# A change to a kernel

A Trainium2 kernel in raw Bass. Each change is traced through the code before it is run; then its result is given, and at the end why.

## The inputs

From the reference program:

~~~python
kernel_name = 'mk_prb_d4_jaxref_r8_78a222'
~~~

The reference program's inputs, by name, type and shape:

~~~text
L0_attn_x: float32 [2, 1024, 128]
L0_attn_Wq: float32 [128, 128]
L0_attn_bq: float32 [128]
L0_attn_Wdown: float32 [128, 32]
L0_attn_bdown: float32 [32]
L0_attn_Wup: float32 [32, 256]
L0_attn_bup: float32 [256]
L0_attn_Wout: float32 [128, 128]
L0_attn_bout: float32 [128]
L0_ffn_Ws: float32 [128, 8]
L0_ffn_bs: float32 [8]
L0_ffn_Wg: float32 [8, 128, 344]
L0_ffn_Wu: float32 [8, 128, 344]
L0_ffn_Wd: float32 [8, 344, 128]
L1_attn_W_in: float32 [128, 512]
L1_attn_conv_k: float32 [4, 128, 256]
L1_attn_conv_b: float32 [256]
L1_attn_W_x: float32 [256, 96]
L1_attn_W_dt: float32 [64, 256]
L1_attn_b_dt: float32 [256]
L1_attn_A_log: float32 [256, 16]
L1_attn_D: float32 [256]
L1_attn_W_out: float32 [256, 128]
L1_ffn_Wg: float32 [128, 16]
L1_ffn_w1: float32 [16, 128, 512]
L1_ffn_w2: float32 [16, 512, 128]
L2_attn_W_qkv: float32 [128, 384]
L2_attn_b_qkv: float32 [384]
L2_attn_W_proj: float32 [128, 128]
L2_attn_b_proj: float32 [128]
L2_ffn_gate_w: float32 [32, 128]
L2_ffn_w1: float32 [32, 128, 96]
L2_ffn_w3: float32 [32, 128, 96]
L2_ffn_w2: float32 [32, 96, 128]
L2_ffn_e_bias: float32 [32]
L3_attn_w_q: float32 [128, 1024]
L3_attn_w_k: float32 [128, 1024]
L3_attn_w_v: float32 [128, 1024]
L3_attn_w_o: float32 [1024, 128]
L3_ffn_hasher_w: float32 [32, 128]
L3_ffn_keys: float32 [32, 32]
L3_ffn_values_down: float32 [32, 128, 32]
L3_ffn_values_up: float32 [32, 32, 128]
L3_ffn_scale: float32 [1]
~~~

## The kernel

This version passes the check below. Parts that the changes do not touch are left out, as marked.

~~~python
from contextlib import ExitStack
import numpy as np
import concourse.bass as bass
from concourse import mybir
F32 = mybir.dt.float32
BF16 = mybir.dt.bfloat16
U32 = mybir.dt.uint32
ALU = mybir.AluOpType
ACT = mybir.ActivationFunctionType
AX = mybir.AxisListType
P = 128
D = 128
B = 2
T = 1024
NT = B * T
TILES = NT // P
CH = 512
NCH = NT // CH
# ... lines 19 to 22 left out
    def __init__(self, sem, base=0):
        self.sem, self.base, self.n = sem, base, 0
# ... lines 25 to 39 left out
    s.sb = lambda name, shape, dt=F32: s.ctx.enter_context(nc.sbuf_tensor(name + tag, shape, dt))
    def sem(name):
        handle = s.ctx.enter_context(nc.semaphore(name + tag))
        if g is not None:
            g.used.append(handle)
        return handle
    s.sem = sem
# ... lines 47 to 58 left out
def setup(nc, g, A):
    s = open_scope(nc, g)
    with s.ctx:
        loaded = s.sem("setup_loaded")
        copied = s.sem("setup_copied")
        block = s.ctx.enter_context(nc.Block())
        @block.sync
        def _(sp):
            sp.dma_start(g.x[:], A["x"].rearrange("(i p) d -> p i d", p=P)).then_inc(loaded, 16)
            sp.dma_start(g.ident[:], A["ident"]).then_inc(loaded, 16)
            sp.wait_ge(loaded, 32)
        @block.vector
        def _(dve):
            dve.wait_ge(loaded, 32)
            nc.vector.tensor_copy(g.identb[:], g.ident[:]).then_inc(copied, 1)
            dve.wait_ge(copied, 1)
def residual_norm(nc, g, first, last):
    s = open_scope(nc, g)
    ps = g.ps
    with s.ctx:
# ... lines 79 to 139 left out
        def _(act):
# ... lines 141 to 144 left out
            for q in range(1, 4, 2):
                act.wait_ge(xturned, q + 1)
                nc.scalar.copy(g.xnT[:, q * CH:(q + 1) * CH], ps[:, 4 + q, :]).then_inc(xcopied, 1)
# ... lines 148 to 158 left out
def head_mixing(nc, g, s, W):
    QB, KB = 6, 7
    ps = g.ps
# ... lines 162 to 205 left out
    outc = s.sem("hm_out_copied")
# ... lines 207 to 213 left out
    def scalar(act, i, step, late):
        if (step, late) in ((0, False), (1, False)):
            e = step
            act.wait_ge(projd, i * 2 + e)
            nc.scalar.copy(xs[:, e, :], g.xnT[:, bass.ds((i * 2 + e) * P, P)]).then_inc(staged, 1)
# ... lines 219 to 222 left out
        if (step, late) in ((4, True), (6, True)):
# ... lines 224 to 227 left out
            nc.scalar.activation(prob[:, e], less[:, e], ACT.Exp, scale=scale).then_inc(expd, 1)
        if (step, late) in ((9, False), (10, False)):
            e = step - 9
            act.wait_ge(turned, i * 2 + e + 1)
            nc.scalar.copy(oT[:, e, :], ps[:, KB, 0:P]).then_inc(tcopied, 1)
        if (step, late) in ((9, True), (10, True)):
            e = step - 9
            act.wait_ge(outd, i * 2 + e + 1)
            nc.scalar.activation(g.branchT[:, bass.ds((i * 2 + e) * P, P)], ps[:, QB, 384:512], ACT.Identity,
                                 bias=bout[:]).then_inc(outc, 1)
    def tensor(pe, i, step, late):
        if (step, late) in ((0, False), (1, True)):
# ... lines 240 to 242 left out
            if e == 0:
                pe.wait_ge(outc, i * 2)
# ... lines 245 to 251 left out
        if (step, late) in ((9, False), (10, False)):
            e = step - 9
            pe.wait_ge(normd, i * 2 + e + 1)
            nc.tensor.transpose(ps[:, KB, 0:P], norm[:, e, :], g.ident[:]).then_inc(turned, 1)
        if (step, late) in ((9, True), (10, True)):
            e = step - 9
            pe.wait_ge(tcopied, i * 2 + e + 1)
            pe.wait_ge(outc, i * 2 + e)
# ... lines 260 to 269 left out
    def gpsimd(pool):
        pool.wait_ge(loaded, ALL)
        with pool.Fori(0, TILES // 2) as i:
            for e in range(2):
# ... lines 274 to 290 left out
                pool.sem_inc(multp, 1)
# ... lines 292 to 300 left out
    def vector(dve, i, step, late):
# ... lines 302 to 320 left out
        for e in range(2):
# ... lines 322 to 334 left out
            if (step, late) == (8 + 2 * e, False):
                dve.wait_ge(vec, n + 3)
                dve.wait_ge(turned, i * 2)
                nc.vector.tensor_tensor(norm[:, e, :].rearrange("p (h d) -> p h d", d=HD), mixed[:, e],
                                        inv[:, e, :, None].to_broadcast([P, HEADS, HD]), ALU.mult).then_inc(normd, 1)
# ... lines 340 to 347 left out
def stage_heads(sp, nc, qk, Q, K, n, landed):
    b, h0 = n // 4, (n % 4) * 4
    for dst, which, terms in ((Q, 0, SPLIT_Q), (K, 1, SPLIT_K)):
        src = qk[which].rearrange("s (h j) n -> s j h n", j=HD)
        for t, part in enumerate(terms):
            sp.dma_start(dst[HD * t:HD * (t + 1), :, :],
                         src[part][:, bass.ds(h0, 4), bass.ds(b * T, T)]).then_inc(landed, 16)
def project_qkv(nc, g, qk, Vp, Q, K, landed, W, qscale):
    s = open_scope(nc, g)
    ps = g.ps
    with s.ctx:
# ... lines 359 to 378 left out
        def _(sp):
# ... lines 380 to 388 left out
            for j in range(2):
                sp.wait_ge(stored[j], 16 * NCH)
# ... lines 391 to 411 left out
        def _(act):
            with act.Fori(0, NCH) as c:
                for j in range(2):
                    act.wait_ge(wholed, c * 2 + (j + 1))
                    act.wait_ge(stored[j], c * 16)
                    nc.scalar.copy(parts[:, j, 0, :], whole[:, j, :]).then_inc(hi_done, 1)
                for j in range(2):
                    act.wait_ge(rest_done, c * 2 + (j + 1))
                    nc.scalar.copy(parts[:, j, 1, :], rest[:, j, :]).then_inc(mid_done, 1)
        @block.vector
        def _(dve):
# ... lines 423 to 427 left out
            with dve.Fori(0, NCH) as c:
                for j in range(2):
                    dve.wait_ge(product, c * 2 + (j + 1))
                    dve.wait_ge(lo_done, c * 2)
                    nc.vector.tensor_scalar(whole[:, j, :], ps[:, j, :], bias[:, j:j + 1], qscale if j == 0 else 1.0,
                                            ALU.add, ALU.mult).then_inc(wholed, 1)
# ... lines 434 to 439 left out
def column_softmax_attention(nc, g, qk, Vp, Q, K, landed, W, outT):
    s = open_scope(nc, g)
    ps = g.ps
    AV = 6
    UN = KT * QUAD
    RING = 3
    PR = 8
    with s.ctx:
# ... lines 448 to 479 left out
        def _(pool):
            pool.sem_inc(vd, VDL)
# ... lines 482 to 486 left out
            def divide(n, e):
                for jt in range(KT):
# ... lines 489 to 491 left out
                    nc.gpsimd.tensor_tensor(vdiv[:, jt % 2, :, 0:HD], V[e][:, jt],
                                            inv[:, jt % 2, :, None].to_broadcast([P, QUAD, HD]), ALU.mult).then_inc(vd, 1)
# ... lines 494 to 504 left out
        def _(pe):
            def scores(n, e, rnd, u):
# ... lines 507 to 511 left out
                bank = 2 * (u % RING)
# ... lines 513 to 544 left out
            pe.sem_inc(av, AVL)
# ... lines 546 to 555 left out
        def _(act):
            def exp(n, u):
# ... lines 558 to 561 left out
                bank = 2 * (u % RING)
# ... lines 563 to 565 left out
            def step(n, more):
# ... lines 567 to 572 left out
                nc.scalar.copy(dst, ps[:, AV:AV + 2, :].rearrange("p b n -> p (b n)")).then_inc(oc, 1)
            act.sem_inc(ex, EXL)
# ... lines 575 to 581 left out
        def _(dve):
# ... lines 583 to 589 left out
            def largest(n, u):
# ... lines 591 to 594 left out
                bank = 2 * (u % RING)
# ... lines 596 to 613 left out
def route(nc, g, W, combT, experts, top, kind, prefetch, meanwhile=None):
    s = open_scope(nc, g)
    ps = g.ps
    E = experts
    with s.ctx:
# ... lines 619 to 645 left out
        copied = s.sem("rt_copied")
# ... lines 647 to 663 left out
        def _(pe):
            pe.wait_ge(loaded, ALL)
            if kind == "keys":
                for c in range(NCH):
                    nc.tensor.matmul(ps[0:32, 1 + c, :], wh[:], g.xnT[:, c * CH:(c + 1) * CH], start=True, stop=True).then_inc(hashed, 1)
                pe.wait_ge(hcopied, NCH)
# ... lines 670 to 682 left out
        def _(act):
            if kind == "keys":
                for c in range(NCH):
                    act.wait_ge(hashed, c + 1)
                    nc.scalar.copy(hT[:, c * CH:(c + 1) * CH], ps[0:32, 1 + c, :]).then_inc(hcopied, 1)
# ... lines 688 to 690 left out
            else:
                act.wait_ge(ve, 2 + TILES)
                nc.scalar.activation(val[:], rest[:], ACT.Exp).then_inc(activ, 1)
# ... lines 694 to 696 left out
            for c in range(NCH):
                act.wait_ge(turned, c + 1)
                nc.scalar.copy(combT[0:3 * E, c * CH:(c + 1) * CH], ps[0:3 * E, 4 + c, :]).then_inc(copied, 1)
            act.wait_ge(copied, NCH)
        @block.vector
        def _(dve):
            done = Count(ve)
            wide = lambda t, k: t[:, :, k:k + 1].to_broadcast([P, TILES, E])
# ... lines 705 to 743 left out
            if kind == "keys":
                done.inc(nc.vector.tensor_scalar(inv[:], inv[:], scale[:, 0:1], None, ALU.mult))
                done.wait(dve)
            done.inc(nc.vector.tensor_tensor(val[:], pick[:], inv[:, :, None].to_broadcast([P, TILES, E]), ALU.mult))
# ... lines 748 to 755 left out
def gated_experts(nc, g, W, experts, hidden, top, kind, gated=True, add=False, add_xn=False, beside=None, meanwhile=None):
# ... lines 757 to 759 left out
    ps = g.ps
    GB, UB, CB, OB = 0, 2, 4, 5
    with s.ctx:
        combT = s.sb("combT", [P, NT], BF16)
        wg = s.sb("wg", [P, FT, P])
        wu = s.sb("wu", [P, FT, P]) if gated else None
# ... lines 766 to 770 left out
        todo = [("wg", wg), ("wd", wd), ("sel", sel)] + ([("wu", wu)] if gated else [])
# ... lines 772 to 776 left out
        route(nc, g, W, combT, experts, top, kind, load_weights, meanwhile)
# ... lines 778 to 786 left out
        summed = s.sem("ge_out_summed")
# ... lines 788 to 803 left out
        def _(pe):
            if side:
                pe.wait_ge(side.loaded, side.all_loaded)
            with pe.Fori(0, NCH) as c:
                where = bass.ds(c * CH, CH)
# ... lines 809 to 814 left out
                for f in range(FT):
# ... lines 816 to 822 left out
                    if gated:
                        nc.tensor.matmul(ps[:, UB + f % 2, :], wu[:, f, :], g.xnT[:, where], start=True, stop=True)
                    pe.wait_ge(hidd, n + f)
                    nc.tensor.matmul(ps[:, CB, :], sel[:, f, :], combT[:, where], start=True, stop=True).then_inc(up, 1)
# ... lines 827 to 832 left out
        def _(act):
            if side:
                act.wait_ge(side.loaded, side.all_loaded)
            with act.Fori(0, NCH) as c:
                n = c * FT
                for f in range(FT):
# ... lines 839 to 841 left out
                    act.wait_ge(gud if gated else hidd, n + (f - 1) if f >= 2 else n)
# ... lines 843 to 846 left out
        def _(dve):
            if side:
                dve.wait_ge(side.loaded, side.all_loaded)
            with dve.Fori(0, NCH) as c:
                n = c * FT
                where = bass.ds(c * CH, CH)
                for f in range(FT):
# ... lines 854 to 859 left out
                    if gated:
                        nc.vector.tensor_tensor(gu[:, f % 2, :], act_g[:, f % 2, :], ps[:, UB + f % 2, :], ALU.mult).then_inc(gud, 1)
                        dve.wait_ge(gud, n + (f + 1))
                    nc.vector.tensor_tensor(hid[:, f % 2, :], (gu if gated else act_g)[:, f % 2, :], ps[:, CB, :],
                                            ALU.mult).then_inc(hidd, 1)
# ... lines 865 to 869 left out
                if add or side:
                    nc.vector.tensor_tensor(g.branchT[:, where], g.branchT[:, where], ps[:, OB, :], ALU.add).then_inc(stored, 1)
                else:
                    nc.vector.tensor_copy(g.branchT[:, where], ps[:, OB, :]).then_inc(stored, 1)
                if add_xn:
                    dve.wait_ge(stored, c + 1)
                    nc.vector.tensor_tensor(g.branchT[:, where], g.branchT[:, where], g.xnT[:, where], ALU.add).then_inc(summed, 1)
            dve.wait_ge(stored, NCH)
            if add_xn:
                dve.wait_ge(summed, NCH)
DI, NS, DTR, TAPS = 256, 16, 64, 4
G = DI // P
PADT = T + TAPS - 1
DT_MIN, DT_MAX = 0.001, 0.1
# ... lines 884 to 890 stand in the diff
    with s.ctx:
        win, convk, convb, wxdt, wxbc, wdt, bdt = (t.weights[n] for n in ("win", "convk", "convb", "wxdt", "wxbc", "wdt", "bdt"))
        xs = s.sb("xs", [P, G, B * PADT])
        dtraw = s.sb("dtraw", [DTR, 2, CH])
        rest = s.sb("rest", [96, 2, CH])
        mid = s.sb("mid", [96, 2, CH], BF16)
        loaded, ALL = t.loaded, 16 * len(t.weights)
        cleared = s.sem("si_cleared")
        xsd, xsc = s.sem("si_xs"), s.sem("si_xs_copied")
        resd, resc = s.sem("si_res"), s.sem("si_res_silu")
        cvd, cvc = s.sem("si_conv"), s.sem("si_u")
# ... lines 902 to 915 stand in the diff
        @block.tensor
        def _(pe):
            pe.wait_ge(loaded, ALL)
            pe.wait_ge(cleared, 1)
            with pe.Fori(0, NCH) as c:
                here = bass.ds(c * CH, CH)
                pe.wait_ge(xsc, c)
                for k in range(G):
                    mm = nc.tensor.matmul(ps[:, XS + k, :], win[:, k, :], g.xnT[:, here], start=True, stop=True)
                mm.then_inc(xsd, 1)
                pe.wait_ge(dpc, c)
                for k in range(G):
                    mm = nc.tensor.matmul(ps[:, RES + k, :], win[:, G + k, :], g.xnT[:, here], start=True, stop=True)
                mm.then_inc(resd, 1)
                pe.wait_ge(xsc, c + 1)
                pe.wait_ge(cvc, c)
                for k in range(G):
                    for tap in range(TAPS):
                        mm = nc.tensor.matmul(ps[:, CV + k, :], convk[:, k, tap, :], xs[:, k, at(c, tap)],
                                              start=(tap == 0), stop=(tap == TAPS - 1))
# ... lines 936 to 941 stand in the diff
                for k in range(G):
                    mm = nc.tensor.matmul(ps[0:96, BCB, :], wxbc[:, k, :], t.uT[:, k, here], start=(k == 0), stop=(k == G - 1))
                mm.then_inc(prd, 1)
                pe.wait_ge(dtc, c + 1)
                pe.wait_ge(resc, c + 1)
                for k in range(G):
                    mm = nc.tensor.matmul(ps[:, RES + k, :], wdt[:, k, :], dtraw[:, 0, :], start=True, stop=True)
                mm.then_inc(dpd, 1)
# ... lines 950 to 957 stand in the diff
                nc.scalar.activation(t.uT[:, 0, here], ps[:, CV, :], ACT.Silu, bias=convb[:, 0:1])
                nc.scalar.activation(t.uT[:, 1, here], ps[:, CV + 1, :], ACT.Silu, bias=convb[:, 1:2]).then_inc(cvc, 1)
# ... lines 960 to 965 stand in the diff
            nc.gpsimd.memset(xs[:], 0.0).then_inc(cleared, 1)
            pool.wait_ge(table_cleared, 16 * ES)
            for i in range(TILES):
                nc.gpsimd.indirect_dma_start(dispatch, bass.IndirectOffsetOnAxis(ap=r.scatter[:, i:i + 1], axis=0),
                                             g.xn[:, i, :], None).then_inc(sent, 16)
            pool.wait_ge(sent, 16 * TILES)
        @block.vector
        def _(dve):
            dve.wait_ge(loaded, ALL)
            with dve.Fori(0, NCH) as c:
                here = bass.ds(c * CH, CH)
# ... lines 977 to 980 left out
                nc.vector.tensor_copy(t.bc[:, here], ps[0:96, BCB, :]).then_inc(bcs, 1)
                dve.wait_ge(bcs, n + 1)
                nc.vector.tensor_tensor(rest[:, 0, :], ps[0:96, BCB, :], t.bc[:, here], ALU.subtract).then_inc(bcs, 1)
                dve.wait_ge(bcs, n + 2)
                nc.vector.tensor_copy(mid[:, 0, :], rest[:, 0, :]).then_inc(bcs, 1)
                dve.wait_ge(bcs, n + 3)
                nc.vector.tensor_copy(t.bc[32:64, here], mid[32:64, 0, :]).then_inc(bcs, 1)
                nc.vector.tensor_tensor(t.bc[64:96, here], rest[64:96, 0, :], mid[64:96, 0, :], ALU.subtract).then_inc(bcs, 1)
                dve.wait_ge(dpd, c + 1)
# ... lines 990 to 1003 stand in the diff
        zero = s.sb("zero", [P, CH], BF16)
        skip = read[:, 0]
        gated = t.du
# ... lines 1007 to 1014 stand in the diff
        readd = s.sem("ss_read")
        summed = s.sem("ss_summed")
        ycopied = s.sem("ss_y_copied")
        gatedd = s.sem("ss_gated")
# ... lines 1019 to 1029 stand in the diff
            pe.sem_inc(summed, 1)
            pe.wait_ge(zeroed, 1)
# ... lines 1032 to 1068 stand in the diff
        def _(act):
            for b in range(B):
                with act.Fori(0, NS // 2) as i:
# ... lines 1072 to 1102 stand in the diff
                                                 bass.IndirectOffsetOnAxis(ap=r.gather[:, i:i + 1], axis=0)).then_inc(got, 16)
        @block.vector
        def _(dve):
            dve.sem_inc(scand, G)
            dve.sem_inc(readd, G)
            nc.vector.memset(zero[:], 0.0).then_inc(zeroed, 1)
            for b in range(B):
                with dve.Fori(0, NS // 2) as i:
# ... lines 1111 to 1126 stand in the diff
                    nc.vector.scalar_tensor_tensor(skip[:, k, :], t.uT[:, k, here], t.Dskip[:, k:k + 1],
                                                   ps[:, Y + 2 * k:Y + 2 * k + 2, :].rearrange("p b n -> p (b n)"),
                                                   ALU.mult, ALU.add).then_inc(ycopied, 1)
                dve.wait_ge(ycopied, (b + 1) * G)
                for k in range(G):
                    nc.vector.tensor_tensor(gated[:, k, here], skip[:, k, :], t.sres[:, k, here], ALU.mult).then_inc(gatedd, 1)
            dve.wait_ge(gatedd, B * G)
            dve.wait_ge(got, 16 * TILES)
            for i in range(TILES):
# ... lines 1136 to 1142 stand in the diff
        t.weights = {n: s.sb(n, list(W[n].shape), BF16 if n == "seln" else F32)
                     for n in ("win", "convk", "convb", "wxdt", "wxbc", "wdt", "bdt", "alog", "seln", "D")}
        t.alog, t.seln, t.Dskip = t.weights["alog"], t.weights["seln"], t.weights["D"]
        t.loaded = s.sem("si_loaded")
        def load_weights(sp):
            for n, d in t.weights.items():
                sp.dma_start(d[:], W[n]).then_inc(t.loaded, 16)
        r.factor = s.sb("factor", [P, TILES])
        r.gather = s.sb("gather", [P, TILES], U32)
        r.scatter = s.sb("scatter", [P, TILES], U32)
        switch_route(nc, g, W, r, load_weights)
        t.sres = s.sb("sres", [P, G, NT])
        t.uT = s.sb("uT", [P, G, NT])
        t.delta = s.sb("delta", [P, G, NT])
# ... lines 1157 to 1165 stand in the diff
    with s.ctx:
        wr = s.sb("wr", [P, ES])
        iota = s.sb("iota", [P, ES])
        tri = s.sb("tri", [P, P], BF16)
        ones = s.sb("ones", [P, P], BF16)
# ... lines 1171 to 1213 left out
        def _(act):
            act.wait_ge(expd, 1)
            nc.scalar.activation(ex[:], less[:], ACT.Exp).then_inc(expd, 1)
            act.wait_ge(expd, 2)
        @block.vector
        def _(dve):
# ... lines 1220 to 1223 left out
            wide = lambda a: a[:, :, None].to_broadcast([P, TILES, ES])
# ... lines 1225 to 1235 left out
            then(nc.vector.tensor_tensor(hot[:], iota[:, None, :].to_broadcast([P, TILES, ES]), wide(idxf), ALU.is_equal))
# ... lines 1237 to 1242 left out
            then(nc.vector.tensor_tensor_scan(upto[:].rearrange("p e i -> p (e i)"), restart[:].rearrange("p e i -> p (e i)"),
                                              tot[:].rearrange("p e i -> p (e i)"), 0.0, ALU.mult, ALU.add))
# ... lines 1245 to 1247 left out
            then(nc.vector.tensor_tensor(place[:], place[:], hot[:], ALU.mult))
            then(nc.vector.tensor_reduce(loc[:], place[:], AX.X, ALU.add))
            then(nc.vector.tensor_scalar(valid[:], loc[:], CAP + 0.5, None, ALU.is_lt))
            then(nc.vector.tensor_tensor(r.factor[:], total[:], valid[:], ALU.mult))
            then(nc.vector.tensor_scalar(loc[:], loc[:], float(CAP), -1.0, ALU.min, ALU.add))
            then(nc.vector.scalar_tensor_tensor(row[:, 0], idxf[:], float(CAP), loc[:], ALU.mult, ALU.add))
            then(nc.vector.tensor_tensor(row[:, 1], row[:, 0], token[:], ALU.subtract))
            then(nc.vector.tensor_tensor(row[:, 2], row[:, 1], valid[:], ALU.mult))
# ... lines 1256 to 1258 left out
def switch_experts(nc, g, W, t, dispatch, expert_out):
    s = open_scope(nc, g)
    ps = g.ps
    HB, OB, TB = 0, 2, 4
    with s.ctx:
# ... lines 1264 to 1280 left out
        def _(sp):
            sp.dma_start(rows[:], dispatch[0:DUMP, :].rearrange("(e p) d -> p e d", p=P)).then_inc(rowsl, 16)
# ... lines 1283 to 1285 left out
            def store(n, e):
                sp.wait_ge(oc, n + 1)
                sp.dma_start(expert_out[bass.ds(n * CAP, CAP), :], eo[:, e % 2, :]).then_inc(os_[e % 2], 16)
            with sp.Fori(0, ES // SLOTS - 1) as i:
                for e in range(SLOTS):
                    sp.wait_ge(od, i * SLOTS + (e + 1))
                    nxt = bass.ds(i * SLOTS + (e + SLOTS), 1)
# ... lines 1293 to 1328 left out
        def _(act):
            nc.scalar.activation(t.delta[:], t.delta[:], ACT.Exp).then_inc(expd, 1)
            nc.scalar.activation(t.A[:], t.alog[:], ACT.Exp).then_inc(expd, 1)
            act.wait_ge(expd, 2)
            nc.scalar.activation(t.delta[:], t.delta[:], ACT.Ln, bias=1.0).then_inc(lnd, 1)
# ... lines 1334 to 1339 left out
        def _(dve):
# ... lines 1341 to 1344 left out
            nc.vector.tensor_scalar(t.delta[:], t.delta[:], DT_MIN, DT_MAX, ALU.max, ALU.min).then_inc(clipd, 1)
            nc.vector.tensor_scalar(t.A[:], t.A[:], -1.0, None, ALU.mult).then_inc(clipd, 1)
            dve.wait_ge(clipd, 2)
            nc.vector.tensor_tensor(t.du[:], t.delta[:], t.uT[:], ALU.mult).then_inc(dud, 1)
# ... lines 1349 to 1360 left out
HALF = KT // 2
# ... lines 1362 to 1366 left out
def dilated_attention(nc, g, W, outT):
    s = open_scope(nc, g)
    ps = g.ps
    PB, TB, OB = 2, 4, 6
    WIDE = 3 * P
    UN = 2 * KT
    with s.ctx:
# ... lines 1374 to 1393 left out
        copied = s.sem("da_copied")
# ... lines 1395 to 1417 left out
        def _(sp):
            sp.dma_start(w[:], W["wqkv"][0]).then_inc(wloaded, 16)
            sp.dma_start(mask[:], W["mask"]).then_inc(const, 16)
            with sp.Fori(0, PAIRS - 1) as hp:
                sp.wait_ge(projected, hp * 2 * NPROJ + 2 * NPROJ)
                sp.dma_start(w[:], W["wqkv"][bass.ds(hp + 1, 1)].rearrange("a p s n -> (a p) s n")).then_inc(wloaded, 16)
# ... lines 1424 to 1426 left out
        def _(pe):
            def project(n, b, j, bank):
                which, c = PROJ[j]
                if j == 0:
                    pe.wait_ge(wloaded, (n // B) * 16 + 16)
# ... lines 1432 to 1442 left out
            def scores(n, b, qt, h):
                u = 2 * qt + h
                if qt == 0:
                    pe.wait_ge(copied, n * NPROJ + NPROJ)
# ... lines 1447 to 1454 left out
            def turn(n, b, qt, h):
# ... lines 1456 to 1459 left out
                for k in range(width(qt) // P):
                    bank, at = (TB, 0) if k == 0 else (TB + 1, k - 1)
                    mm = nc.tensor.transpose(ps[:, bank, at * P:(at + 1) * P], probs[qt % 2][h][:, k * P:(k + 1) * P], g.ident[:])
                mm.then_inc(tr, 1)
            def weigh(n, b, qt):
                pe.wait_ge(ev_dve, n * UN + (2 * qt + 2))
                pe.wait_ge(ev_act, n * UN + (2 * qt + 2))
                half = qt // HALF
# ... lines 1468 to 1482 left out
            def slot(n, b, i, more):
# ... lines 1484 to 1490 left out
                if more:
                    for j in IN_SLOT[i]:
                        pe.wait_ge(copied, (n + 1) * NPROJ + max(j - 1, 0))
# ... lines 1494 to 1512 left out
        def _(act):
            def copy_projected(n, b, j, bank):
# ... lines 1515 to 1517 left out
                if which == "q":
# ... lines 1519 to 1521 left out
                    nc.scalar.activation(Q[b][1][rows, c * CH:(c + 1) * CH], ps[rows, bank, :], ACT.Copy,
                                         scale=HEAD3 ** -0.5).then_inc(copied, 1)
                elif which == "v":
                    nc.scalar.copy(V[b][:, 4 * c:4 * c + 4, :], ps[:, bank, :].rearrange("p (k d) -> p k d", d=P)).then_inc(copied, 1)
# ... lines 1526 to 1532 left out
            def copy_turned(n, b, qt, h):
# ... lines 1534 to 1537 left out
                nc.scalar.copy(farT[h][:, c0:c1, :, qt, :], src).then_inc(ev_act, 1)
            def copy_out(n, b, half):
                act.wait_ge(av, n * KT + 4 * (half + 1))
                dst = outT[:, bass.ds(n // B, 1), b * T + half * CH:b * T + (half + 1) * CH].rearrange("p a n -> p (a n)")
                nc.scalar.copy(dst, ps[:, OB + half, :]).then_inc(oc, 1)
# ... lines 1543 to 1557 left out
            act.wait_ge(cleared, 2 * B + 2)
# ... lines 1559 to 1563 left out
            with act.Fori(0, PAIRS - 1) as hp:
                for i in range(2, B * KT + 2):
                    slot(hp * B + i // KT, i // KT % B, i % KT, True)
            for i in range(2, B * KT):
                slot((PAIRS - 1) * B + i // KT, i // KT, i % KT, i < KT)
            end = B * PAIRS - 1
# ... lines 1570 to 1572 left out
            act.wait_ge(oc, 2 * B * PAIRS)
        @block.gpsimd
        def _(pool):
            for b in range(B):
# ... lines 1577 to 1581 left out
        def _(dve):
            def copy_projected(n, b, j, bank):
                which, c = PROJ[j]
                dve.wait_ge(projected, n * NPROJ + (j + 1))
                dve.wait_ge(copied, n * NPROJ + j)
                if which == "k":
                    nc.vector.tensor_copy(K[b][:, c * CH:(c + 1) * CH], ps[:, bank, :]).then_inc(copied, 1)
                else:
                    nc.vector.tensor_copy(VR[b][:, c], ps[:, bank, :].rearrange("p (r d) -> p r d", d=P)).then_inc(copied, 1)
            def largest(n, b, qt, h):
# ... lines 1592 to 1596 left out
                nc.vector.tensor_scalar(negmax[:, u:u + 1], mx[:, u:u + 1], -1.0, None, ALU.mult).then_inc(mxd, 1)
# ... lines 1598 to 1602 left out
            def divide(n, b, qt, h):
# ... lines 1604 to 1607 left out
                nc.vector.tensor_scalar(p[:, 0:m], p[:, 0:m], inv[:, u:u + 1], None, ALU.mult).then_inc(divd, 1)
# ... lines 1609 to 1639 left out
            with dve.Fori(0, PAIRS - 1) as hp:
                for i in range(2, B * KT + 2):
                    slot(hp * B + i // KT, i // KT % B, i % KT, True)
            for i in range(2, B * KT):
                slot((PAIRS - 1) * B + i // KT, i // KT, i % KT, i < KT)
            end = B * PAIRS - 1
# ... lines 1646 to 1649 left out
def output_projection(nc, g, s, W, outT, terms, by_residue=False):
    OPB, OPN = 1, 3
    ps = g.ps
    wo = s.sb("op_weights", [P, terms, P])
# ... lines 1654 to 1658 left out
    def sync(sp):
        sp.dma_start(wo[:], W["wout"]).then_inc(loaded, 16)
        if bo:
            sp.dma_start(bo[:], W["bout"]).then_inc(loaded, 16)
    def tensor(pe):
        pe.wait_ge(loaded, ALL)
        for c in range(NCH):
            if c >= OPN:
                pe.wait_ge(stored, c - OPN + 1)
            for q in range(terms):
                mm = nc.tensor.matmul(ps[:, OPB + c % OPN, :], wo[:, q, :], outT[:, q, c * CH:(c + 1) * CH],
                                      start=(q == 0), stop=(q == terms - 1))
            mm.then_inc(product, 1)
    def scalar(act):
        act.wait_ge(loaded, ALL)
        for c in range(NCH):
            act.wait_ge(product, c + 1)
            dst, src = g.branchT[:, c * CH:(c + 1) * CH], ps[:, OPB + c % OPN, :]
# ... lines 1677 to 1681 left out
            else:
                nc.scalar.copy(dst, src).then_inc(stored, 1)
        act.wait_ge(stored, NCH)
# ... lines 1685 to 1687 left out
def program(nc, A, out, scratch, layers=(0, 1, 2, 3)):
    g = open_scope(nc)
    with g.ctx:
        g.x = g.sb("x", [P, TILES, D])
        g.xn = g.sb("xn", [P, TILES, D])
        g.xnT = g.sb("xnT", [P, NT])
        g.branchT = g.sb("branchT", [P, NT])
# ... lines 1695 to 1700 stand in the diff
                clear_semaphores(nc, g.used)
            residual_norm(nc, g, first=(n == 0), last=False)
            LAYERS[layer](nc, g, A, scratch)
        residual_norm(nc, g, first=False, last=True)
        finish(nc, g, out)
def weights(A, layer):
    return {k[3:]: v for k, v in A.items() if k.startswith(f"L{layer}_")}
def layer0(nc, g, A, scratch):
# ... lines 1709 to 1715 stand in the diff
    with s.ctx:
        outT = s.sb("outT", [P, HEADS // QUAD, NT])
        ss = open_scope(nc, g)
        with ss.ctx:
            Vp = ss.sb("Vp", [P, TILES, P])
# ... lines 1721 to 1723 left out
            project_qkv(nc, g, scratch["qk"], Vp, Q, K, landed, W, float(HD) ** -0.5)
            column_softmax_attention(nc, g, scratch["qk"], Vp, Q, K, landed, W, outT)
        projection = output_projection(nc, g, s, W, outT, HEADS // QUAD)
        gated_experts(nc, g, W, experts=32, hidden=96, top=4, kind="sigmoid", add=True, meanwhile=projection)
def layer3(nc, g, A, scratch):
    W = weights(A, 3)
    s = open_scope(nc, g)
    with s.ctx:
        outT = s.sb("outT3", [P, PAIRS, NT])
        dilated_attention(nc, g, W, outT)
        projection = output_projection(nc, g, s, W, outT, PAIRS, by_residue=True)
        gated_experts(nc, g, W, experts=32, hidden=32, top=4, kind="keys", gated=False, add=True, add_xn=True,
                      meanwhile=projection)
LAYERS = {0: layer0, 1: layer1, 2: layer2, 3: layer3}
def _layouts(i):
    f, bf = np.float32, np.dtype("bfloat16")
    A = {"x": i["L0_attn_x"].reshape(NT, D), "ident": np.eye(P, dtype=f)}
# ... lines 1741 to 1759 left out
    half = lambda v: v.reshape(G, P).T
    wx = i["L1_attn_W_x"].reshape(G, P, DTR + 2 * NS).transpose(1, 0, 2)
    A["L1_win"] = i["L1_attn_W_in"].reshape(D, 4, P)
    A["L1_convk"] = i["L1_attn_conv_k"].reshape(TAPS, P, G, P).transpose(1, 2, 0, 3)
    A["L1_convb"] = half(i["L1_attn_conv_b"])
# ... lines 1765 to 1767 left out
    A["L1_bdt"] = half(i["L1_attn_b_dt"])
    A["L1_alog"] = i["L1_attn_A_log"].reshape(G, P, NS).transpose(1, 0, 2)
    A["L1_D"] = half(i["L1_attn_D"])
    A["L1_wo"] = i["L1_attn_W_out"].reshape(G, P, D).transpose(1, 0, 2)
    A["L1_seln"] = np.broadcast_to(np.concatenate([np.eye(2 * NS)] * 3)[:, :, None], (96, 2 * NS, P)).astype(bf)
# ... lines 1773 to 1776 left out
    A["L1_token"] = (DUMP + np.arange(NT)).reshape(TILES, P).T.astype(f)
# ... lines 1778 to 1827 left out
    A["L3_wkeys"] = i["L3_ffn_keys"].T
    A["L3_scale"] = np.broadcast_to(i["L3_ffn_scale"], (P, 1))
    return {k: np.ascontiguousarray(v) for k, v in A.items()}
def _make(nc, A, out_shape, **options):
    aps = {k: nc.dram_tensor("in_" + k, v.shape, mybir.dt.from_np(v.dtype), kind="ExternalInput").ap() for k, v in A.items()}
# ... lines 1833 to 1838 stand in the diff
    import concourse.bacc as bacc
    from concourse.bass_utils import run_bass_kernel_spmd
    nc = bacc.Bacc("TRN2", target_bir_lowering=False, num_devices=1)
    A = _layouts({k: np.asarray(v) for k, v in inputs.items()})
    _make(nc, A, (NT, D))
    r = run_bass_kernel_spmd(nc, [{"in_" + k: v for k, v in A.items()}], core_ids=[0])
    return r.results[0]["out_x"].reshape(B, T, D)
~~~

## The check

Each version is built for the chip and then run in the instruction-level simulator with its race detector on. The run must end, and the outputs must be finite and agree with the reference within bounds. A version can fail by a data race, a semaphore race, a deadlock, NaN or inf, wrong values, a read of memory that it has not written, or a refusal by the build. The simulator fills memory that was never written with NaN and refuses most reads of bytes that still belong to an earlier tile. The race detector takes semaphore waits and drains, with what follows from them, as order. Queue order serves between TensorE's matmuls and transposes, except in the row-tile case below; on another engine it does not order a compute instruction's write after an earlier compute instruction's read, whatever the distance. It also counts as data races, when nothing orders them, two engines on one PSUM bank and 32-partition quadrant, reads included; two matmuls from different row tiles of one tiling mode into one bank and quadrant; and two Pool instructions in which different Q7 cores both read or both write the same 16 partitions, the cores being counted from each operand's start partition. A wait on an engine's compute instruction covers its earlier compute instructions. Most reads of SBUF or PSUM bytes last written under another tensor's name are refused, padding included.

## Change 1, to the kernel above

~~~diff
--- before.py
+++ after.py
@@ -884,7 +884,7 @@
 ES, CAP, FH = 16, P, 512
 FS = FH // P
 DUMP = ES * CAP
-def scan_inputs(nc, g, W, t, r, dispatch):
+def scan_inputs(nc, g, W, t, r, dispatch, b_rows):
     s = open_scope(nc, g)
     ps = g.ps
     XS, RES, CV, DTB, BCB = 0, 2, 4, 6, 7
@@ -902,14 +902,21 @@
         prd, dtc = s.sem("si_dt_bc"), s.sem("si_dt_copied")
         bcs = s.sem("si_bc_split")
         dpd, dpc = s.sem("si_dt_projected"), s.sem("si_dt_clamped")
+        brow = s.sb("b_row", [NS, 2, CH])
+        bcopied, bstored = s.sem("si_b_copied"), [s.sem(f"si_b_stored{e}") for e in range(2)]
         zero_rows = s.sb("zero_rows", [P, D])
-        zeroed, table_cleared, sent = s.sem("si_zeroed"), s.sem("si_table_cleared"), s.sem("si_sent")
+        zeroed, table_cleared, sent = s.sem("si_zeroed"), s.sem("si_table_cleared"), g.rows_sent
         block = s.ctx.enter_context(nc.Block())
         @block.sync
         def _(sp):
             sp.wait_ge(zeroed, 1)
             for e in range(ES):
                 sp.dma_start(dispatch[e * CAP:(e + 1) * CAP, :], zero_rows[:]).then_inc(table_cleared, 16)
+            for c in range(NCH):
+                sp.wait_ge(bcopied, c + 1)
+                sp.dma_start(b_rows[:, c * CH:(c + 1) * CH], brow[:, c % 2, :]).then_inc(bstored[c % 2], 16)
+            for e in range(2):
+                sp.wait_ge(bstored[e], 16 * NCH // 2)
             sp.wait_ge(loaded, ALL)
         def at(c, tap=TAPS - 1):
             return bass.ds(c * CH + (c // 2) * (TAPS - 1) + tap, CH)
@@ -936,6 +943,7 @@
                 mm.then_inc(cvd, 1)
                 pe.wait_ge(cvc, c + 1)
                 pe.wait_ge(dtc, c)
+                pe.wait_ge(bcopied, c)
                 pe.wait_ge(bcs, c * 5)
                 for k in range(G):
                     nc.tensor.matmul(ps[0:DTR, DTB, :], wxdt[:, k, :], t.uT[:, k, here], start=(k == 0), stop=(k == G - 1))
@@ -950,8 +958,8 @@
         @block.scalar
         def _(act):
             act.wait_ge(loaded, ALL)
-            with act.Fori(0, NCH) as c:
-                here = bass.ds(c * CH, CH)
+            for c in range(NCH):
+                here = slice(c * CH, (c + 1) * CH)
                 act.wait_ge(resd, c + 1)
                 nc.scalar.activation(t.sres[:, :, here], ps[:, RES:RES + G, :], ACT.Silu).then_inc(resc, 1)
                 act.wait_ge(cvd, c + 1)
@@ -960,6 +968,10 @@
                 act.wait_ge(prd, c + 1)
                 act.wait_ge(dpd, c)
                 nc.scalar.copy(dtraw[:, 0, :], ps[0:DTR, DTB, :]).then_inc(dtc, 1)
+                if c >= 2:
+                    act.wait_ge(bstored[c % 2], 16 * (c // 2))
+                act.wait_ge(bcs, c * 5 + 2)
+                nc.scalar.copy(brow[:, c % 2, :], ps[0:NS, BCB, :]).then_inc(bcopied, 1)
         @block.gpsimd
         def _(pool):
             nc.gpsimd.memset(zero_rows[:], 0.0).then_inc(zeroed, 1)
@@ -990,14 +1002,14 @@
                 nc.vector.tensor_scalar(t.delta[:, 0, here], ps[:, RES, :], bdt[:, 0:1], 0.0, ALU.add, ALU.min)
                 nc.vector.tensor_scalar(t.delta[:, 1, here], ps[:, RES + 1, :], bdt[:, 1:2], 0.0, ALU.add, ALU.min).then_inc(dpc, 1)
             dve.wait_ge(dpc, NCH)
-def state_scan(nc, g, W, t, r, expert_out):
+def state_scan(nc, g, W, t, r, b_rows, expert_out):
     s = open_scope(nc, g)
     ps = g.ps
-    BB, CB, Y = 0, 2, 4
+    CB, DB, Y = 0, 2, 4
+    RING = 4
+    wide = lambda bank: ps[:, bank:bank + 2, :].rearrange("p b n -> p (b n)")
     with s.ctx:
-        bsp = s.sb("b_spread", [P, 2, T])
-        csp = s.sb("c_spread", [P, 2, T])
-        decay = s.sb("decay", [P, 2, G, T])
+        bsp = s.sb("b_spread", [P, RING, T])
         drive = s.sb("drive", [P, 2, G, T])
         state = s.sb("state", [P, G, T])
         read = s.sb("read", [P, 2, G, T])
@@ -1007,8 +1019,8 @@
         wo = s.sb("wo", [P, G, P])
         loaded = s.sem("ss_loaded")
         zeroed = s.sem("ss_zeroed")
-        spread = s.sem("ss_spread")
-        copied = s.sem("ss_spread_copied")
+        bloaded = [s.sem(f"ss_b_loaded{e}") for e in range(RING)]
+        spread = s.sem("ss_c_spread")
         decayd = s.sem("ss_decay")
         drived = s.sem("ss_drive")
         scand = s.sem("ss_scan")
@@ -1019,11 +1031,18 @@
         outd = s.sem("ss_out")
         outc = s.sem("ss_out_copied")
         back = s.sb("back", [P, TILES, D])
-        got, addd = s.sem("ss_got"), s.sem("ss_added")
+        got, addd = g.rows_back, s.sem("ss_added")
         block = s.ctx.enter_context(nc.Block())
         @block.sync
         def _(sp):
             sp.dma_start(wo[:], W["wo"]).then_inc(loaded, 16)
+            for n in range(B * NS):
+                b, m = n // NS, n % NS
+                if n >= RING:
+                    sp.wait_ge(drived, (n - RING) * G + G)
+                sp.dma_start(bsp[:, n % RING, :], b_rows[m, b * T:(b + 1) * T].partition_broadcast(P)).then_inc(bloaded[n % RING], 16)
+            for e in range(RING):
+                sp.wait_ge(bloaded[e], 16 * B * NS // RING)
             sp.wait_ge(loaded, 16)
         @block.tensor
         def _(pe):
@@ -1032,37 +1051,39 @@
             pe.wait_ge(loaded, 16)
             def spread_state(b, m):
                 n = m + b * NS
-                pe.wait_ge(copied, n * 2)
-                for j, bank in ((0, BB), (1, CB)):
-                    for half in range(2):
-                        mm = nc.tensor.matmul(ps[:, bank + half, :], t.seln[:, bass.ds(m + j * NS, 1), :].rearrange("k a p -> k (a p)"),
-                                              t.bc[:, b * T + half * CH:b * T + (half + 1) * CH], start=True, stop=True)
-                    mm.then_inc(spread, 1)
-            def sum_state(m, e):
-                for k in range(G):
-                    pe.wait_ge(readd, m * G + (G + k + 1))
-                    for half in range(2):
-                        mm = nc.tensor.matmul(ps[:, Y + 2 * k + half, :], g.ident[:], read[:, e, k, half * CH:(half + 1) * CH],
-                                              start=False, stop=False, skip_group_check=True)
-                mm.then_inc(summed, 1)
+                pe.wait_ge(readd, n * G + G)
+                for half in range(2):
+                    mm = nc.tensor.matmul(ps[:, CB + half, :], t.seln[:, bass.ds(m + NS, 1), :].rearrange("k a p -> k (a p)"),
+                                          t.bc[:, b * T + half * CH:b * T + (half + 1) * CH], start=True, stop=True)
+                mm.then_inc(spread, 1)
+            def sum_state(m, e, k):
+                pe.wait_ge(readd, m * G + (G + k + 1))
+                for half in range(2):
+                    mm = nc.tensor.matmul(ps[:, Y + 2 * k + half, :], g.ident[:], read[:, e, k, half * CH:(half + 1) * CH],
+                                          start=False, stop=False, skip_group_check=True)
+                if k == G - 1:
+                    mm.then_inc(summed, 1)
             for b in range(B):
                 pe.wait_ge(ycopied, b * G)
                 for k in range(2 * G):
                     nc.tensor.matmul(ps[:, Y + k, :], zero[:, 0:P], zero[:], start=True, stop=False, skip_group_check=True)
                 spread_state(b, 0)
-                spread_state(b, 1)
                 with pe.Fori(0, NS // 2 - 1) as i:
                     for e in range(2):
-                        spread_state(b, i * 2 + (e + 2))
-                        sum_state(i * 2 + (b * NS + e), e)
-                sum_state(b * NS + NS - 2, 0)
-                sum_state(b * NS + NS - 1, 1)
+                        sum_state(i * 2 + (b * NS + e), e, 0)
+                        spread_state(b, i * 2 + (e + 1))
+                        sum_state(i * 2 + (b * NS + e), e, 1)
+                sum_state(b * NS + NS - 2, 0, 0)
+                spread_state(b, NS - 1)
+                sum_state(b * NS + NS - 2, 0, 1)
+                for k in range(G):
+                    sum_state(b * NS + NS - 1, 1, k)
             for c in range(NCH):
                 pe.wait_ge(gatedd, (c // 2 + 1) * G)
                 if c >= 2:
                     pe.wait_ge(outc, c - 1)
                 for k in range(G):
-                    mm = nc.tensor.matmul(ps[:, BB + c % 2, :], wo[:, k, :], gated[:, k, c * CH:(c + 1) * CH],
+                    mm = nc.tensor.matmul(ps[:, CB + c % 2, :], wo[:, k, :], gated[:, k, c * CH:(c + 1) * CH],
                                           start=(k == 0), stop=(k == G - 1))
                 mm.then_inc(outd, 1)
         @block.scalar
@@ -1072,31 +1093,24 @@
                     for e in range(2):
                         m = i * 2 + e
                         n = i * 2 + (b * NS + e)
-                        act.wait_ge(spread, n * 2 + 1)
-                        act.wait_ge(drived, n * G)
-                        nc.scalar.copy(bsp[:, e, :], ps[:, BB:BB + 2, :].rearrange("p b n -> p (b n)")).then_inc(copied, 1)
-                        act.wait_ge(spread, n * 2 + 2)
-                        act.wait_ge(readd, n * G)
-                        nc.scalar.copy(csp[:, e, :], ps[:, CB:CB + 2, :].rearrange("p b n -> p (b n)")).then_inc(copied, 1)
-                        act.wait_ge(scand, n * G)
                         for k in range(G):
-                            nc.scalar.activation(decay[:, e, k, :], t.delta[:, k, b * T:(b + 1) * T], ACT.Exp,
+                            act.wait_ge(scand, n * G + (G + k))
+                            nc.scalar.activation(wide(DB), t.delta[:, k, b * T:(b + 1) * T], ACT.Exp,
                                                  scale=t.A[:, k, bass.ds(m, 1)]).then_inc(decayd, 1)
             for c in range(NCH):
                 act.wait_ge(outd, c + 1)
-                nc.scalar.copy(g.branchT[:, c * CH:(c + 1) * CH], ps[:, BB + c % 2, :]).then_inc(outc, 1)
+                nc.scalar.copy(g.branchT[:, c * CH:(c + 1) * CH], ps[:, CB + c % 2, :]).then_inc(outc, 1)
             act.wait_ge(outc, NCH)
         @block.gpsimd
         def _(pool):
-            pool.sem_inc(drived, G)
             for b in range(B):
-                with pool.Fori(0, NS // 2) as i:
-                    for e in range(2):
-                        n = i * 2 + (b * NS + e)
-                        pool.wait_ge(copied, n * 2 + 1)
-                        pool.wait_ge(scand, n * G)
+                with pool.Fori(0, NS // RING) as i:
+                    for e in range(RING):
+                        n = i * RING + (b * NS + e)
+                        pool.wait_ge(bloaded[e], i * 16 + (b * NS // RING + 1) * 16)
                         for k in range(G):
-                            nc.gpsimd.tensor_tensor(drive[:, e, k, :], t.du[:, k, b * T:(b + 1) * T], bsp[:, e, :],
+                            pool.wait_ge(scand, n * G + k)
+                            nc.gpsimd.tensor_tensor(drive[:, e % 2, k, :], t.du[:, k, b * T:(b + 1) * T], bsp[:, e, :],
                                                     ALU.mult).then_inc(drived, 1)
                 for i in range(b * TILES // B, (b + 1) * TILES // B):
                     nc.gpsimd.indirect_dma_start(back[:, i, :], None, expert_out,
@@ -1111,16 +1125,15 @@
                     for e in range(2):
                         n = i * 2 + (b * NS + e)
                         dve.wait_ge(summed, n)
-                        dve.wait_ge(readd, n * G + G)
                         for k in range(G):
                             dve.wait_ge(decayd, n * G + (k + 1))
-                            dve.wait_ge(drived, n * G + (G + k + 1))
-                            nc.vector.tensor_tensor_scan(state[:, k, :], decay[:, e, k, :], drive[:, e, k, :], 0.0,
+                            dve.wait_ge(drived, n * G + (k + 1))
+                            dve.wait_ge(readd, n * G + (k + 1))
+                            nc.vector.tensor_tensor_scan(state[:, k, :], wide(DB), drive[:, e, k, :], 0.0,
                                                          ALU.mult, ALU.add).then_inc(scand, 1)
-                        for k in range(G):
                             dve.wait_ge(scand, n * G + (G + k + 1))
-                            dve.wait_ge(copied, n * 2 + 2)
-                            nc.vector.tensor_tensor(read[:, e, k, :], state[:, k, :], csp[:, e, :], ALU.mult).then_inc(readd, 1)
+                            dve.wait_ge(spread, n + 1)
+                            nc.vector.tensor_tensor(read[:, e, k, :], state[:, k, :], wide(CB), ALU.mult).then_inc(readd, 1)
                 dve.wait_ge(summed, (b + 1) * NS + 1)
                 here = slice(b * T, (b + 1) * T)
                 for k in range(G):
@@ -1136,7 +1149,7 @@
                 nc.vector.scalar_tensor_tensor(g.x[:, i, :], back[:, i, :], r.factor[:, i:i + 1], g.x[:, i, :],
                                                ALU.mult, ALU.add).then_inc(addd, 1)
             dve.wait_ge(addd, TILES)
-def scan_and_experts(nc, g, W, dispatch, expert_out):
+def scan_and_experts(nc, g, W, dispatch, expert_out, b_rows):
     s = open_scope(nc, g)
     t, r = Tensors(), Tensors()
     with s.ctx:
@@ -1157,9 +1170,9 @@
         t.du = s.sb("du", [P, G, NT])
         t.A = s.sb("A", [P, G, NS])
         t.bc = s.sb("bc", [96, NT], BF16)
-        scan_inputs(nc, g, W, t, r, dispatch)
+        scan_inputs(nc, g, W, t, r, dispatch, b_rows)
         switch_experts(nc, g, W, t, dispatch, expert_out)
-        state_scan(nc, g, W, t, r, expert_out)
+        state_scan(nc, g, W, t, r, b_rows, expert_out)
 def switch_route(nc, g, W, r, prefetch):
     s = open_scope(nc, g)
     ps = g.ps
@@ -1695,6 +1708,7 @@
         g.ident = g.sb("ident", [P, P])
         g.identb = g.sb("identb", [P, P], BF16)
         g.ps = g.ctx.enter_context(nc.psum_tensor("ps", [P, 8, CH], F32))
+        g.rows_sent, g.rows_back = g.sem("rows_sent"), g.sem("rows_back")
         setup(nc, g, A)
         for n, layer in enumerate(layers):
             if n == 2:
@@ -1709,7 +1723,7 @@
     W = weights(A, 0)
     gated_experts(nc, g, W, experts=8, hidden=344, top=2, kind="softmax", beside=head_mixing)
 def layer1(nc, g, A, scratch):
-    scan_and_experts(nc, g, weights(A, 1), scratch["dispatch"], scratch["expert_out"])
+    scan_and_experts(nc, g, weights(A, 1), scratch["dispatch"], scratch["expert_out"], scratch["b_rows"])
 def layer2(nc, g, A, scratch):
     W = weights(A, 2)
     s = open_scope(nc, g)
@@ -1833,6 +1847,7 @@
     out = nc.dram_tensor("out_x", out_shape, F32, kind="ExternalOutput").ap()
     scratch = {"qk": nc.dram_tensor("qk_parts", (2, 3, P, NT), BF16, kind="Internal").ap(),
                "dispatch": nc.dram_tensor("dispatch", (DUMP + NT, D), F32, kind="Internal").ap(),
+               "b_rows": nc.dram_tensor("b_rows", (NS, NT), F32, kind="Internal").ap(),
                "expert_out": nc.dram_tensor("expert_out", (DUMP, D), F32, kind="Internal").ap()}
     program(nc, aps, out, scratch, **options)
 def kernel(**inputs):
~~~

### Trace

1. Hunks in order.
- `scan_inputs` gains `b_rows`, buffer `brow` [16, 2, 512], semaphores `bcopied` and `bstored[2]`. `sent` becomes `g.rows_sent`. SP gains four stores and waits.
- PE gains `pe.wait_ge(bcopied, c)`. The ACT loop is unrolled and copies `ps[0:NS, BCB]` (bank 7).
- `state_scan`: banks become CB 0-1, DB 2-3, Y 4-7. `bsp` becomes a ring of 4. `csp`, `decay` and `copied` go, and `bloaded[4]` arrives.
- SP loads B rows by broadcast. PE order and `sum_state` change. ACT writes decay into PSUM. Pool loses `sem_inc(drived, G)`. DVE merges its two k loops. The output projection uses CB.
- Signatures, the DRAM tensor `b_rows` (16, 2048) and two global semaphores are added.

2. Bank 7 in `scan_inputs`. Can ACT and DVE read it together? DVE's reads of BCB are the `tensor_copy` (bcs n+1) and the `subtract` (n+2); the next three instructions read `rest` and `mid`. There are five increments per chunk, matching `pe.wait_ge(bcs, c * 5)`. ACT waits `c * 5 + 2`: 2, 7, 12, 17. Both DVE reads have completed by then. PE rewrites the bank in chunk c only after `bcopied >= c`, so ACT's copy of chunk c-1 is done. DVE's next read needs `prd`, which follows that. Ordered.

3. Can these waits form a cycle? At chunk 0, ACT needs resd, cvd, prd, then increments dtc, then waits bcs 2. DVE's printed path to bcs 2 needs the BCB product only; lines 977 to 980 are left out. PE's dpd matmul needs dtc and resc, both posted before ACT's new wait. At chunk 1, PE waits bcopied 1, posted after bcs 2. No cycle on the printed lines.

4. `brow` slots. Chunks 0 and 1 write slots 0 and 1. Chunk 2 waits `bstored[0] >= 16` and chunk 3 waits `bstored[1] >= 16`. The second store on each semaphore is issued only after bcopied 3 or 4, so 16 can only mean the full first store. The final wait is 16*4//2 = 32, two stores each. The column ranges in `b_rows` are disjoint and cover 0..2047; all 16 rows are written. The Trainium skill's DMA page says that only the full increment shows landed data; that is what is awaited here.

5. Are rows 0:16 of bank 7 the B values? The old `seln` pick used `m + j * NS`, j=0 for B and 1 for C, out of 32 rows repeated three times as hi, mid and lo. The fp32 product rows 0..15 are therefore B itself. C still uses `m + NS` from `t.bc`. The values hold.

6. SP loads in `state_scan`. The source `b_rows[m, b*T:(b+1)*T].partition_broadcast(P)` is 128 x 1024 with a repeated source, which is legal. n=0..3 load at once. n=4 waits drived 2, n=16 waits 26, n=31 waits 56. Drive n posts 2n+1 and 2n+2 now that the initial increment is gone; so 2 means drive 0 finished, and 56 means drive 27 finished. Slot reuse is covered.

7. Pool waits on `bloaded[e]`: n = 4i + 16b + e, load index in the slot is i + 4b, wait is 16(i + 4b + 1). First trip 16; b=0, i=3: 64; b=1, i=0: 80; last 128. SP's final wait is 16*32//4 = 128. Load n+4 is issued only after drive n, which already consumed load n, so no two loads share a slot semaphore in flight.

8. `drive` has two slots. Scand starts at 2; scan (n,k) leaves 2+2n+k+1. Pool waits 2n+k. For n=2,k=0 it is 4, which is scan (0,1) done, past (0,0). For n=2,k=1 it is 5, scan (1,0) done. For n=31,k=1, 63 is scan (30,0), past (29,1). Safe. Startup: n=0 needs 0 and 1, n=1 needs 2 and 3; 3 comes from scan (0,0), whose drive was made earlier.

9. Single decay buffer in banks 2-3. ACT waits 2n+2+k. n=0,k=0: 2, the initial value. n=0,k=1: 3, scan (0,0) finished. n=1,k=0: 4, scan (0,1). n=31,k=1: 65, scan (31,0). Each overwrite follows the previous reader. DVE waits `decayd >= 2n+k+1`, exactly that write. Neither PE nor another DVE instruction touches banks 2-3 in this phase. The output is fp32, a legal ScalarE write to PSUM, 1024 elements per partition. Per the Trainium skill's PSUM page, VectorE may take one tensor from PSUM: the scan has DB in PSUM and `drive` in SBUF; the multiply has `state` in SBUF and CB in PSUM. Both fit.

10. `state[:, k]` on DVE. Readd starts at 2; read (n,k) leaves 2n+k+3. The scan waits 2n+k+1, which is read (n-1,k). The following multiply waits scand 2n+k+3, its own scan. Both same-engine hazards are semaphore ordered.

11. CB has one buffer. `spread_state` for n waits readd 2n+2, meaning read (n-1,1) is done. It posts spread n+1, which both multiplies await. PE order: spread 0; sum (0,0), spread 1, sum (0,1); the loop's last trip i=6,e=1 sums 13 and spreads 14; then sum (14,0), spread 15, sum (14,1), sum (15,0), (15,1). Spread 1 waits readd 4, read (0,1), which needs spread 0, decay (0,1) and drive (0,1), none of them behind spread 1. No cycle. Every state is summed once, with the slot parity right: 14 uses e=0, 15 uses e=1.

12. `read` slots. Summed starts at 1; sum n leaves n+2. DVE waits n, so sum n-2 is complete. The increment sits on the last matmul of k=1, and the k=0 matmuls are earlier in PE order. End waits are 17 and 33, matching.

13. Batch boundary. `skip = read[:, 0]` is read by the gating multiply, then overwritten by read (16,0). Is that ordered on DVE? The wait for scan (16,0), issued after the gating multiply, covers it. Y banks are cleared after `ycopied >= 2`. `gated` overwrites batch 0 of `t.du`, whose Pool reads fed scans already awaited.

14. Projection on banks 0-1: PE has waited readd for (31,1) in its last sum, so DVE has left CB. c=2 waits outc 1, c=3 waits outc 2. ACT reads after outd. Clean.

15. Global semaphores: `rows_sent` and `rows_back` start at zero, and layer 1 runs once, so 16*TILES is right for each. Those made in g's scope are outside `g.used`, so the clear at n == 2 skips them, and nothing later uses them. Space: `brow` adds 4 KiB; `state_scan` loses 16 KiB net. The scope-closing code is left out; SP's final waits for `bstored` at 32 separate store and load of `b_rows`.

16. Weighing: no printed count or bank pairing fails. The riskiest new access is the decay write to the single buffer in banks 2-3, closed by `act.wait_ge(scand, n * G + (G + k))`; next is the CB rewrite, closed by `pe.wait_ge(readd, n * G + G)`. The remaining doubt is in the builder's handling of the broadcast and semaphore allocation. The forecast is a pass.

Verdict before the run: it passes the check (chance of passing: 88 in 100).

### Result

The version passed the check.

## Why change 1 passed

A near version failed with a data race:

~~~text
PsumBankConflict: PSUM bank conflict (core 0): Activation READ(ps) and the earlier DVE READ(ps) both use PSUM bank 7, partitions 0-31, and nothing orders them: the earlier instruction is DVE instruction #567 and engine Activation is only synchronized with DVE instructions through #566.
Prior Instruction I-1984 : DVE TensorCopy out=[dt.bfloat16@bc_6_set:R[DVE_tmp_1987][[2048, 96], [1, 512]]] in=[dt.float32@ps_set+3584:[[4096, 96], [1, 512]]]  update:S[si_bc_split_8]++1
Current Instruction I-1873 : ACT TensorCopy out=[dt.float32@b_row_8_set:[[1024, 16], [1, 512]]] in=[dt.float32@ps_set+3584:[[4096, 16], [1, 512]]]  update:S[si_b_copied_8]++1
~~~

From that version to this one:

~~~diff
--- before.py
+++ after.py
@@ -906,5 +906,5 @@
         bcopied, bstored = s.sem("si_b_copied"), [s.sem(f"si_b_stored{e}") for e in range(2)]
         zero_rows = s.sb("zero_rows", [P, D])
-        zeroed, table_cleared, sent = s.sem("si_zeroed"), s.sem("si_table_cleared"), s.sem("si_sent")
+        zeroed, table_cleared, sent = s.sem("si_zeroed"), s.sem("si_table_cleared"), g.rows_sent
         block = s.ctx.enter_context(nc.Block())
         @block.sync
@@ -971,4 +971,5 @@
                 if c >= 2:
                     act.wait_ge(bstored[c % 2], 16 * (c // 2))
+                act.wait_ge(bcs, c * 5 + 2)
                 nc.scalar.copy(brow[:, c % 2, :], ps[0:NS, BCB, :]).then_inc(bcopied, 1)
         @block.gpsimd
@@ -1031,5 +1032,5 @@
         outc = s.sem("ss_out_copied")
         back = s.sb("back", [P, TILES, D])
-        got, addd = s.sem("ss_got"), s.sem("ss_added")
+        got, addd = g.rows_back, s.sem("ss_added")
         block = s.ctx.enter_context(nc.Block())
         @block.sync
@@ -1708,4 +1709,5 @@
         g.identb = g.sb("identb", [P, P], BF16)
         g.ps = g.ctx.enter_context(nc.psum_tensor("ps", [P, 8, CH], F32))
+        g.rows_sent, g.rows_back = g.sem("rows_sent"), g.sem("rows_back")
         setup(nc, g, A)
         for n, layer in enumerate(layers):
~~~

The easiest place to break is PSUM bank 7 in `scan_inputs`. PE posts `prd` for the `BCB` product. ACT waits `prd` before its copies; DVE's own wait for the product stands in left-out lines. DVE then reads the bank with `nc.vector.tensor_copy(t.bc[:, here], ps[0:96, BCB, :])` and with the subtract into `rest`. The change adds a third reader, ACT's copy of `ps[0:NS, BCB, :]` into `brow`.

The rule comes from the check's text and the message: two engines on one bank and 32-partition quadrant must be ordered, reads included. `act.wait_ge(bcs, c * 5 + 2)` orders them, since five `bcs` increments fall in each chunk and the first two belong to the two bank readers. In the other direction, `pe.wait_ge(bcopied, c)` keeps PE from refilling the bank before ACT's copy is done.

The near version lacks exactly that ACT wait. Its message names DVE I-1984, the first `bc` copy, and ACT I-1873, the `brow` copy, both at offset 3584 = 7 * 512, with ACT synchronized only through #566 while the read is #567. The output address is slot 0 of `b_row`, so likely chunk 0. The subtract is unordered there as well (not run). The moved `rows_sent` and `rows_back` semaphores play no part in this message.

On trn2 the PSUM skill page measures ScalarE-read against VectorE-read as a collision with wrong data; this kernel was not run on a chip.

The trace in hindsight. The forecast was right. Step 2 decided it: it counted two bank-7 reads, five increments, and ACT waits of 2, 7, 12 and 17, all of which recount correctly. Steps 6 to 12 also recount correctly, including drive waits 2, 26 and 56, `bloaded` up to 128, and the decay wait of 65 for n=31, k=1. Step 16 ranked the decay write first, while the near run broke at the access of step 2, which the ranking left out. Step 3 rested on left-out lines before DVE's first copy, step 15 on the left-out body of the scope code, and step 5 inferred the row layout of `wxbc`. The pass settles these for the simulator, together with the doubts about the broadcast and semaphore allocation.

To carry over. When a change gives a second engine its own read of a PSUM bank and 32-partition quadrant that another engine also reads, check that it is ordered with the other engine's reads there, by a wait on one side or the other, since a shared wait on the producing matmul leaves the two reads unordered. Check too that the next matmul into the bank waits for both readers.
